# A change to a kernel

A Trainium2 kernel in raw Bass. Each change is traced through the code before it is run; then its result is given, and at the end why.

## The inputs

From the reference program:

~~~python
kernel_name = 'mk_cond_seq_d2_seqx_r4_c9cc2d'
~~~

The reference program's inputs, by name, type and shape:

~~~text
x: float32 [128, 64, 256]
itok_B_0_7: int32 [128]
itok_B_0_15: int32 [128]
L0_cond_Wi: float32 [8, 256, 1024]
L0_cond_bi: float32 [8, 1024]
L0_cond_Wo: float32 [8, 1024, 256]
L0_cond_bo: float32 [8, 256]
L0_cond_gamma: float32 [8, 256]
L0_cond_beta: float32 [8, 256]
L1_cond_down_W: float32 [64, 256]
L1_cond_down_b: float32 [64]
L1_cond_up_W: float32 [256, 64]
L1_cond_up_b: float32 [256]
L1_cond_expert_W: float32 [16, 64, 64]
L1_cond_expert_b: float32 [16, 64]
L1_cond_domain_emb: float32 [16, 64]
L1_cond_ln_gamma: float32 [256]
L1_cond_ln_beta: float32 [256]
~~~

## The kernel

This version passes the check below. Parts that the changes do not touch are left out, as marked.

~~~python
import concourse.bass as bass
from concourse import mybir
from contextlib import ExitStack
B, S, D = 128, 64, 256
E0, I = 8, 1024
E1, A = 16, 64
P = 128
KD, KI = D // P, I // P
TILES = B // 2 + E0 // 2
SLOTS = 2 * TILES
ENTRIES = E1 + 2
WCH, NCH = 512, 8
CHUNKS = E0 * NCH
QC = WCH // 2
FIRST_CHUNKS = NCH
SLOTS_W = 4
XS, HS, WS = 8.0, 8.0, 512.0
AS, CS = 8.0, 512.0
EPS0, EPS1 = 1e-12, 1e-5
LEAD = NCH
STEPS = TILES + 5
GROUP, PARTS = 32, 3
IDX_SP = 0
IDX_PE = IDX_SP + 6 * STEPS
IDX_EXP = IDX_PE + 4 * STEPS + 3
IDX_CHUNK = IDX_EXP + TILES + 2
IDX_LEN = IDX_CHUNK + E0
def build(nc, t):
    fp32, f16, i32 = mybir.dt.float32, mybir.dt.float16, mybir.dt.int32
    ALU, ACT, AX = mybir.AluOpType, mybir.ActivationFunctionType, mybir.AxisListType
    ctx = ExitStack()
    with ctx:
        def sb(name, shape, dt=fp32):
            return ctx.enter_context(nc.sbuf_tensor(name, shape, dt))
        def pb(name, shape):
            return ctx.enter_context(nc.psum_tensor(name, shape, fp32))
        def sem(name):
            return ctx.enter_context(nc.semaphore(name))
        W = [sb(f"W{c}", [P, E0, 2, 2, QC], f16) for c in range(NCH)]
        w_flat = [w[:, :, :, :, :].rearrange("p e u r q -> p (e u r q)") for w in W]
        PLACE = 2 * WCH
# ... lines 42 to 44 left out
        gb_c = sb("gb_c", [P, E0 * 2 * KD])
        lng = sb("lng", [P, D])
        lnb = sb("lnb", [P, D])
        upT = sb("upT", [P, D])
        downT = sb("downT", [P, KD, 2, A])
# ... lines 50 to 65 left out
        st1 = sb("st1", [P, 9])
        mv = sb("mv", [P, 2, 2])
        rs = sb("rs", [P, 2])
        z1 = sb("z1", [P, D])
        gb_tile = sb("gb_tile", [P, 2 * KD])
        yT = sb("yT", [P, KD, P])
        sel_tile = sb("sel_tile", [P, 4, P], f16)
        yg = sb("yg", [P, 2, D])
        a1 = sb("a1", [P, P])
        a1s = sb("a1s", [P, 2, P], f16)
# ... lines 76 to 79 left out
        def home(c, place):
            return W[c][:, place, :, :, :].rearrange("p u r q -> p (u r q)").bitcast(fp32)
        first_stage = [home(m, E0 - 2) for m in range(FIRST_CHUNKS)]
        taken = [0] * NCH
        def early(c, *shape):
            n = shape[0] if len(shape) == 1 else shape[0] * shape[1]
            a = home(c, E0 - 1)[:, taken[c]:taken[c] + n]
            taken[c] += n
            return a if len(shape) == 1 else a.rearrange("p (a b) -> p a b", b=shape[1])
        ew = [early(0, E1 // 2, A), early(1, E1 // 2, A)]
        wt = [early(2, 8, A), yg[:, :, :].rearrange("p a (b c) -> p (a b) c", c=A)]
        embb = early(3, 4, GROUP)
        oh_all = early(3, 4, GROUP)
# ... lines 93 to 99 left out
        before = early(6, SLOTS)
# ... lines 101 to 140 left out
        g_in = sem("g_in")
        ln_in = sem("ln_in")
        first_in = [sem(f"first_in{n}") for n in range(FIRST_CHUNKS)]
        w_in = [sem(f"w_in{n}") for n in range(SLOTS_W)]
# ... lines 145 to 147 left out
        CHUNK_READY, FIRST_READY, SRC_READY, TILE_READY, ALL_READY = 1, 2, 3, 4, 5
        iota_ready = sem("iota_ready")
        const_ready = sem("const_ready")
        ident_ready = sem("ident_ready")
        sort_step = sem("sort_step")
        pool_step = sem("pool_step")
        onehot_ready = sem("onehot_ready")
        counted = sem("counted")
        slots_ready = sem("slots_ready")
        src_row = sem("src_row")
        tile_rows = sem("tile_rows")
        dst_rows = sem("dst_rows")
        sel_rows = sem("sel_rows")
        cols_ready = sem("cols_ready")
        idx_ready = sem("idx_ready")
        turned = sem("turned")
        wt_ready = sem("wt_ready")
        embb_ready = sem("embb_ready")
        u_summed = sem("u_summed")
        u_ready = sem("u_ready")
        b_summed = sem("b_summed")
        b_ready = sem("b_ready")
        bo_ready = sem("bo_ready")
        parts_ready = sem("parts_ready")
        sel_ready = sem("sel_ready")
        c_round = sem("c_round")
        c_copied = sem("c_copied")
        c_hi = sem("c_hi")
        c_plain_hi = sem("c_plain_hi")
        c_plain = sem("c_plain")
        w_first_hi = sem("w_first_hi")
        w_first = sem("w_first")
        w_hi = sem("w_hi")
        w_lo = sem("w_lo")
        xhi_done = sem("xhi_done")
        x_split = sem("x_split")
        bi_done = sem("bi_done")
        s1_half = sem("s1_half")
        gelu_half = sem("gelu_half")
        hhi_half = sem("hhi_half")
        hlo_half = sem("hlo_half")
        s2_done = sem("s2_done")
        r1_done = sem("r1_done")
        st1_done = sem("st1_done")
        mv1_done = sem("mv1_done")
        rs_done = sem("rs_done")
        z1_done = sem("z1_done")
        tr_done = sem("tr_done")
        gb_done = sem("gb_done")
        yT_done = sem("yT_done")
        yg_done = sem("yg_done")
        down_done = sem("down_done")
        a1_done = sem("a1_done")
        a1_hi = sem("a1_hi")
        a1_lo = sem("a1_lo")
        sel_done = sem("sel_done")
        up_done = sem("up_done")
        r2_done = sem("r2_done")
        st2_done = sem("st2_done")
        mv2_done = sem("mv2_done")
        z2_done = sem("z2_done")
        zg_done = sem("zg_done")
        y_done = sem("y_done")
        block = ctx.enter_context(nc.Block())
        def need(eng, s, value):
            if isinstance(value, int) and value <= 0:
                return
            eng.wait_ge(s, value)
        def index(eng, at, top):
            return nc.values_load(idx[0:1, bass.ds(at, 1)], engines=[eng.engine], min_val=0, max_val=top,
                                  skip_runtime_bounds_check_because="the sorting clips every index")
        def indices(eng, at, count, top):
            return nc.values_load_multi_w_load_instructions(
                idx[0:1, bass.ds(at, count)], engines=[eng.engine], min_val=0, max_val=top,
                skip_runtime_bounds_check_because="the sorting clips every index")[1]
        HALF = [slice(0, A), slice(A, 2 * A)]
        def own(parts_n):
            return a1_own[P - parts_n:P, :].rearrange("p (b s) -> p b s", s=S)[:, 0:4:3, :]
        def exists(i):
            return not isinstance(i, int) or 0 <= i < TILES
        def run(eng, step, unroll=4, ahead=0):
            lead, mid = LEAD - ahead, CHUNKS - FIRST_CHUNKS - ahead
            for i in range(lead):
                j = i + ahead
                step(i, i % 2, i % 4, (j % NCH, (j + FIRST_CHUNKS) // NCH, j % SLOTS_W))
            tail = mid + (TILES - 2 - mid) // 4 * 4
            for begin, end, weights, times in ((lead, mid, True, unroll), (mid, tail, False, 4)):
                with eng.Fori(0, (end - begin) // times) as n:
                    i = eng.snap(n * times + begin)
                    for q in range(times):
                        step(i + q, q % 2, (begin + q) % 4,
                             (q, n + (FIRST_CHUNKS + LEAD) // NCH, (LEAD + q) % SLOTS_W) if weights else False)
            for i in range(tail, STEPS):
                step(i, i % 2, i % 4, False)
        def loads(i, parity, each):
            n = 16 * each
            return ((i - parity) // 2 + 1) * n if isinstance(i, int) else (i - parity) * (n // 2) + n
        def w_loads(i, slot_n):
            if isinstance(i, int):
                return 16 * ((i - slot_n) // SLOTS_W + 1)
            return (i - slot_n) * (16 // SLOTS_W) + 16
        FIRST_ORDER = (0, 2, 1, 3, 4, 5, 6, 7)
        @block.sync
        def _(sp):
            AHEAD = 2
            for n in range(2):
                sp.dma_start(tok_i[:, n:n + 1], t[f"itok{n}"].rearrange("(p a) -> p a", a=1)).then_inc(tok_in[n], 16)
            for n in range(2):
                sp.dma_start(ew[n][HALF[0], :, :], t["expert_W"][:, n * E1 // 2:(n + 1) * E1 // 2, :])\
                  .then_inc(expert_in, 16)
            for n in range(2):
                sp.dma_start(upT[HALF[n], :], t["up_W"]).then_inc(up_in, 16)
            for n in range(2):
                half = HALF[n]
                for k in range(KD):
                    sp.dma_start(downT[:, k, n, :], t["down_W"][k * P:k * P + P, :]).then_inc(adapter_in, 16)
                sp.dma_start(downb[half, :], t["down_b"].rearrange("(p a) -> p a", a=1)).then_inc(adapter_in, 16)
            def inside(b):
                return [nc.s_assert_within(r, 0, B - 1, skip_runtime_bounds_check_because="the sorting clips every index")
                        for r in b]
            def load_turned(b, i, parity):
                need(sp, x_split, i - 1)
                for n in range(2):
                    sp.dma_start(x_T[:, parity, :, S * n:S * n + S],
                                 t["xT"][bass.ds(b[n] * P, P), :].rearrange("p (k s) -> p k s", k=KD))\
                      .then_inc(xT_in[parity], 16)
            def load_natural(b, i, parity):
                need(sp, r1_done, i - 1)
                for n in range(2):
                    sp.dma_start(x_nat[S * n:S * n + S, parity, :], t["x"][bass.ds(b[n] * S, S), :])\
                      .then_inc(xnat_in[parity], 16)
            def load_later(j, expert, m, slot_n):
                if not isinstance(j, int) or j >= SLOTS_W:
                    sp.wait_ge(w_lo, j - (SLOTS_W - 1))
                sp.dma_start(stage[:, slot_n, :], t["w"][bass.ds((expert + m) * P, P), :]).then_inc(w_in[slot_n], 16)
            def first_chunk(place_n):
                return index(sp, IDX_CHUNK + place_n, CHUNKS - NCH)
# ... lines 285 to 293 left out
            sp.dma_start(g_t[:, :], t["gamma"].partition_broadcast(P)).then_inc(g_in, 16)
            for dst, name in ((lng, "ln_gamma"), (lnb, "ln_beta")):
                sp.dma_start(dst[:, :], t[name].partition_broadcast(P)).then_inc(ln_in, 16)
            sp.wait_ge(idx_ready, ALL_READY)
            def step(i, parity, four, weights):
                if weights:
                    if weights[0] == 0:
                        expert[0] = first_chunk(weights[1])
                    load_later(i + AHEAD, expert[0], weights[0], weights[2])
                if exists(i + 2) or exists(i - 5):
                    b = indices(sp, 6 * i + IDX_SP, 6, SLOTS - 1)
                if exists(i + 2):
                    load_turned(inside(b[2:4]), i + 2, parity)
                if exists(i - 5):
                    sp.wait_ge(y_done, i - 4)
                    for n in range(2):
                        sp.dma_start(t["out"][bass.ds(b[4 + n] * S, S), :], y[S * n:S * n + S, 1 - parity, :])\
                          .then_inc(y_out[1 - parity], 16)
                if exists(i):
                    load_natural(inside(b[0:2]), i, parity)
            run(sp, step, NCH, AHEAD)
            for n in range(2):
                sp.wait_ge(y_out[n], 16 * TILES)
        @block.gpsimd
        def _(pool):
            pool.iota(cols[:, 0:1], [[0, 1]], base=0, channel_multiplier=1,
                      allow_small_or_imprecise_dtypes=True).then_inc(iota_ready, 1)
            pool.iota(iota_g[:, :], [[1, GROUP]], base=0, channel_multiplier=0,
                      allow_small_or_imprecise_dtypes=True).then_inc(iota_ready, 1)
            pool.memset(ones[:, :], 1.0).then_inc(iota_ready, 1)
            pool.iota(below[:, :], [[1, P]], base=0, channel_multiplier=-1,
                      allow_small_or_imprecise_dtypes=True).then_inc(iota_ready, 1)
            pool.iota(iota_r[:, :], [[1, SLOTS]], base=0, channel_multiplier=0,
                      allow_small_or_imprecise_dtypes=True).then_inc(iota_ready, 1)
            pool.memset(cols[:, 1:2], 1.0).then_inc(iota_ready, 1)
            pool.memset(oh_all[:, :, :], 0.0).then_inc(iota_ready, 1)
            pool.memset(neg_half[:, 0:2], -0.5).then_inc(const_ready, 1)
            pool.memset(st1[:, 6:8], 0.0).then_inc(const_ready, 1)
            pool.memset(st1[:, 8:9], EPS0 * D).then_inc(const_ready, 1)
            pool.memset(st2[:, 6:8], 0.0).then_inc(const_ready, 1)
            pool.memset(st2[:, 8:9], EPS1 * D).then_inc(const_ready, 1)
            pool.memset(a1s[:, :, :], 0.0).then_inc(const_ready, 1)
            n_pool = [0]
            def link(ins):
                n_pool[0] += 1
                ins.then_inc(pool_step, 1)
                pool.wait_ge(pool_step, n_pool[0])
            link(pool.memset(sel9[0:E0 + 1, :, :], 0.0))
            link(pool.affine_select(out=sel9[0:E0 + 1, 0:PARTS, :], in_=sel9[0:E0 + 1, 0:PARTS, :],
                                    compare_op=ALU.not_equal, fill=1.0, base=ENTRIES,
                                    pattern=[[0, PARTS], [-1, GROUP]], channel_multiplier=1))
            link(pool.affine_select(out=sel9[0:E0 + 1, 0:PARTS, 0:ENTRIES], in_=sel9[0:E0 + 1, 0:PARTS, 0:ENTRIES],
                                    compare_op=ALU.is_ge, fill=1.0, base=E0 - 1,
                                    pattern=[[0, PARTS], [0, ENTRIES]], channel_multiplier=-1))
            link(pool.memset(embb[HALF[0], :, :], 0.0))
            link(pool.memset(parts[:, :], 0.0))
            link(pool.memset(bo_parts[:, :], 0.0))
            pool.wait_ge(emb_in, 2 * 16)
            def thrice(a):
                return a.unsqueeze(1).to_broadcast([a.shape[0], PARTS, a.shape[1]])
            link(pool.tensor_tensor(embb[HALF[0], 0:PARTS, 0:E1], thrice(exb[HALF[0], :]), thrice(emb[HALF[0], :]),
                                    ALU.add))
            link(pool.tensor_copy(embb[HALF[0], 0:PARTS, E1:E1 + 1], thrice(emb[HALF[0], 0:1])))
            pool.tensor_copy(embb[HALF[0], 0:PARTS, E1 + 1:E1 + 2], thrice(emb[HALF[0], E1 - 1:E1]))\
                .then_inc(embb_ready, 1)
            def split_rows(whole, left, half, dst):
                for n in range(PARTS):
                    high = half[:, n * D:n * D + D]
                    link(pool.tensor_copy(high, whole if n == 0 else left))
                    at = slice(GROUP * n, GROUP * n + GROUP)
                    link(pool.tensor_copy(dst[at, :], high[at, :]))
                    if n < PARTS - 1:
                        link(pool.tensor_tensor(left, whole if n == 0 else left, high, ALU.subtract))
            pool.wait_ge(b_ready, 1)
            split_rows(b_s[:, :], b_rest, b_16, bo_parts)
            pool.sem_inc(bo_ready, 1)
            pool.wait_ge(idx_ready, TILE_READY)
            pool.wait_ge(cols_in, 2 * 16)
            def gather_bi(e, i, parity):
                need(pool, gelu_half, 2 * i - 2)
                pool.tensor_copy(bi_tile[:, parity, :], bi_c[:, bass.ds(e * KI, KI)]).then_inc(bi_done, 1)
            gather_bi(index(pool, IDX_EXP, E0 - 1), 0, 0)
            def step(i, parity, four, weights):
                e_third, e_before, _, _, e_next = indices(pool, i + (IDX_EXP - 3), 5, E0 - 1)
                if exists(i - 5):
                    last = y[:, 1 - parity, :]
                    pool.wait_ge(z2_done, i - 4)
                    if isinstance(i, int) and i == 5:
                        pool.wait_ge(ln_in, 2 * 16)
                    pool.tensor_tensor(last, last, lng[:, :], ALU.mult).then_inc(zg_done, 1)
                    pool.wait_ge(zg_done, i - 4)
                    pool.tensor_tensor(last, last, lnb[:, :], ALU.add).then_inc(y_done, 1)
                if exists(i - 3):
                    if isinstance(i, int) and i == 3:
                        pool.wait_ge(g_in, 16)
                    pool.wait_ge(z1_done, i - 2)
                    pool.tensor_tensor(yg[:, 1 - parity, :], z1[:, :], g_t[:, bass.ds(e_third * D, D)], ALU.mult)\
                        .then_inc(yg_done, 1)
                both = slice(0 if exists(i - 2) else 1, 2 if exists(i - 4) else 1)
                if exists(i - 2) or exists(i - 4):
                    if exists(i - 2):
                        pool.wait_ge(mv1_done, i - 1)
                    if exists(i - 4):
                        pool.wait_ge(mv2_done, i - 3)
                    pool.tensor_tensor(rs[:, both], mv[:, both, 1], neg_half[:, both], ALU.pow).then_inc(rs_done, 1)
                if exists(i - 2):
                    need(pool, yT_done, i - 2)
                    pool.tensor_copy(gb_tile[:, :], gb_c[:, bass.ds(e_before * 2 * KD, 2 * KD)]).then_inc(gb_done, 1)
                if exists(i):
                    if isinstance(i, int) and i == 0:
                        pool.wait_ge(sel_ready, 1)
                    need(pool, up_done, i - 3)
                    pool.tensor_copy(sel_tile[:, four, :].rearrange("p (n s) -> p n s", n=2),
                                     sel[:, bass.ds(2 * i, 2)].unsqueeze(2).to_broadcast([P, 2, S]))\
                        .then_inc(sel_done, 1)
                if exists(i + 1):
                    gather_bi(e_next, i + 1, 1 - parity)
                if isinstance(i, int) and i == 1:
                    pool.wait_ge(u_ready, 1)
                    pool.wait_ge(w_first, 1)
                    split_rows(u_s[:, :], rest[:, :], part_16, parts)
                    pool.sem_inc(parts_ready, 1)
            run(pool, step)
        @block.scalar
        def _(act):
            def high(out, place_n, staged):
                return nc.scalar.activation(W[out][:, bass.ds(place_n, 1), :, 0, :],
                                            staged.rearrange("p (a u q) -> p a u q", a=1, u=2), ACT.Copy, scale=WS)
            act.dma_start(exb[HALF[0], :], t["expert_b"]).then_inc(emb_in, 16)
            act.dma_start(emb[HALF[0], :], t["emb"]).then_inc(emb_in, 16)
            act.dma_start(bo_rows, t["bo"].rearrange("(e d) -> e d", d=D)).then_inc(bo_in, 16)
            act.dma_start(rows9[0:E0, :], t["beta"].rearrange("(e d) -> e d", d=D)).then_inc(rows_in, 16)
            act.dma_start(rows9[E0:E0 + 1, :], t["up_b"].rearrange("(a d) -> a d", a=1)).then_inc(rows_in, 16)
            act.dma_start(bi_c[:, :], t["bi"]).then_inc(cols_in, 16)
            act.dma_start(gb_c[:, :], t["gb"]).then_inc(cols_in, 16)
            act.wait_ge(const_ready, 6)
            nc.scalar.activation(neg_half[:, 2:3], neg_half[:, 0:1], ACT.Gelu)
            act.wait_ge(turned, 1)
            for n in range(2):
                four = ph_flat[1][:, n * 4 * A:(n + 1) * 4 * A].rearrange("p (a b) -> p a b", b=A)
                nc.scalar.copy(wt[n].rearrange("p (a t) b -> p a t b", t=2),
                               four.unsqueeze(2).to_broadcast([P, 4, 2, A])).then_inc(wt_ready, 1)
            def copy_round(r, banks):
                for n in range(2):
                    act.wait_ge(c_round, 2 * r + n + 1)
                    nc.scalar.activation(ctab[:, 4 * r + n:4 * r + n + 3:2, 0, :],
                                         banks[n].rearrange("p (a d) -> p a d", d=D), ACT.Copy, scale=CS)\
                        .then_inc(c_hi, 1)
            act.wait_ge(b_summed, 1)
            nc.scalar.copy(b_s[:, :], ph_flat[0][:, 0:D]).then_inc(b_ready, 1)
            act.wait_ge(idx_ready, FIRST_READY)
            b = indices(act, IDX_SP, 2, B - 1)
            for n in range(2):
                act.dma_start(x_T[:, 0, :, S * n:S * n + S],
                              t["xT"][bass.ds(b[n] * P, P), :].rearrange("p (k s) -> p k s", k=KD))\
                   .then_inc(xT_in[0], 16)
            both = [ph_flat[1][:, 0:WCH], ph_flat[1][:, WCH:2 * WCH]]
            copy_round(0, both)
            def high_x(i, parity):
                act.wait_ge(xT_in[parity], loads(i, parity, 2))
                need(act, s1_half, 2 * i - 2)
                nc.scalar.activation(x_hi[:, parity, :, :], x_T[:, parity, :, :], ACT.Copy, scale=XS)\
                    .then_inc(xhi_done, 1)
# ... lines 457 to 467 left out
            def gelu(i, parity, half):
                if half == 0:
                    act.wait_ge(bi_done, i + 1)
                act.wait_ge(s1_half, 2 * i + (half + 1))
                need(act, hlo_half, 2 * i + (half - 1))
                for c in range(half * KI // 2, (half + 1) * KI // 2):
                    ins = nc.scalar.activation(h[:, c, :], p_h[parity][:, c, :], ACT.Gelu,
                                               bias=bi_tile[:, parity, c:c + 1], scale=1.0 / (XS * WS))
                ins.then_inc(gelu_half, 1)
            def high_h(i, parity, half):
                cols_h = slice(half * KI // 2, (half + 1) * KI // 2)
                act.wait_ge(gelu_half, 2 * i + (half + 1))
                nc.scalar.activation(h_hi[:, parity, cols_h, :], h[:, cols_h, :], ACT.Copy, scale=HS)\
                    .then_inc(hhi_half, 1)
            def step(i, parity, four, weights):
                if exists(i + 1):
                    high_x(i + 1, 1 - parity)
                if weights:
                    act.wait_ge(w_in[weights[2]], w_loads(i, weights[2]))
                    high(weights[0], weights[1], stage[:, weights[2], :]).then_inc(w_hi, 1)
                if exists(i - 3):
                    act.wait_ge(down_done, i - 2)
                    need(act, a1_lo, i - 3)
                    if isinstance(i, int) and i == 3:
                        act.wait_ge(adapter_in, 6 * 16)
                    nc.scalar.activation(a1[:, :], p_d[:, 0:P], ACT.Gelu, bias=downb[:, :]).then_inc(a1_done, 1)
                    act.wait_ge(a1_done, i - 2)
                    need(act, up_done, i - 3)
                    nc.scalar.activation(own(P), a1[:, :].rearrange("p (n s) -> p n s", n=2), ACT.Copy, scale=AS)\
                        .then_inc(a1_hi, 1)
                if exists(i):
                    gelu(i, parity, 0)
                    high_h(i, parity, 0)
                    gelu(i, parity, 1)
                if isinstance(i, int) and i < 2:
                    copy_round(2 + i, [p_t[:, :], p_d[:, :]])
                if exists(i - 2):
                    act.wait_ge(tr_done, i - 1)
                    act.wait_ge(gb_done, i - 1)
                    for k in range(KD):
                        ins = nc.scalar.activation(yT[:, k, :], p_t[:, k * P:k * P + P], ACT.Identity,
                                                   bias=gb_tile[:, KD + k:KD + k + 1], scale=gb_tile[:, k:k + 1])
                    ins.then_inc(yT_done, 1)
                if exists(i):
                    high_h(i, parity, 1)
            run(act, step, NCH)
        @block.vector
        def _(dve):
            n_sort = [0]
            def link(ins):
                n_sort[0] += 1
                ins.then_inc(sort_step, 1)
                dve.wait_ge(sort_step, n_sort[0])
            v = nc.vector
            def wide(a):
                return a.unsqueeze(2).to_broadcast([a.shape[0], a.shape[1], E0])
            def rows(a, n):
                return a.unsqueeze(1).to_broadcast([a.shape[0], n, a.shape[1]])
# ... lines 526 to 532 left out
            link(v.tensor_copy(tok[:, 0:1], tok_i[:, 0:1]))
            link(v.tensor_scalar(tmp[:, 0:1], tok[:, 0:1], 0.0, float(E0), ALU.is_lt, ALU.mult))
            link(v.tensor_tensor(tmp[:, 1:2], tok[:, 0:1], tmp[:, 0:1], ALU.add))
            link(v.tensor_scalar(cols[:, 3:4], tmp[:, 1:2], 0.0, float(E0 - 1), ALU.max, ALU.min))
            v.tensor_scalar(onehot[:, :], iota_e, cols[:, 3:4], None, ALU.is_equal).then_inc(onehot_ready, 1)
            dve.wait_ge(tok_in[1], 16)
            link(v.tensor_copy(tok[:, 1:2], tok_i[:, 1:2]))
            link(v.tensor_scalar(tmp[:, 2:3], tok[:, 1:2], -1.0, float(E1), ALU.max, ALU.min))
            link(v.tensor_scalar(tmp[:, 0:1], tmp[:, 2:3], 0.0, float(E1 + 1), ALU.is_lt, ALU.mult))
            link(v.tensor_scalar(tmp[:, 1:2], tmp[:, 2:3], float(E1), None, ALU.is_ge))
            link(v.tensor_tensor(tmp[:, 3:4], tmp[:, 2:3], tmp[:, 0:1], ALU.add))
            link(v.tensor_tensor(tmp[:, 2:3], tmp[:, 3:4], tmp[:, 1:2], ALU.add))
            link(v.tensor_scalar(cols[:, 2:3], tmp[:, 2:3], 2.0 * D, None, ALU.mult))
            dve.wait_ge(counted, 1)
            link(v.tensor_scalar(count_i[:, :], p_u[:, 0:E0], 1.0, None, ALU.add))
            link(v.tensor_scalar(even_i[:, :], count_i[:, :], 2 * B - 2, None, ALU.bitwise_and))
            link(v.tensor_copy(two_pairs[:, :], even_i[:, :]))
            link(v.scalar_tensor_tensor(key[:, :], two_pairs[:, :], float(E0), iota_e, ALU.mult, ALU.subtract))
            link(v.tensor_tensor(ahead[:, :, :], rows(key[:, :], E0), wide(key[:, :]), ALU.is_gt))
            link(v.tensor_reduce(place[:, :], ahead[:, :, :], AX.X, ALU.add))
            link(v.tensor_tensor(cube[0:1, :, :], rows(place[0:1, :], E0), wide(iota_e[0:1, :]), ALU.is_equal))
            link(v.tensor_tensor(cube[0:1, :, :], cube[0:1, :, :], rows(iota_e[0:1, :], E0), ALU.mult))
            link(v.tensor_reduce(ord_f[:, :], cube[0:1, :, :], AX.X, ALU.add))
            v.tensor_scalar(idx[:, IDX_CHUNK:IDX_LEN], ord_f[:, :], float(NCH), None, ALU.mult).then_inc(idx_ready, 1)
            link(v.tensor_tensor(cube[:, :, :], ahead[:, :, :], rows(two_pairs[:, :], E0), ALU.mult))
            link(v.tensor_reduce(first[:, :], cube[:, :, :], AX.X, ALU.add))
            dve.wait_ge(counted, 2)
            link(v.tensor_tensor(where[:, :], first[:, :], p_o[:, 0:E0], ALU.add))
            link(v.tensor_tensor(where[:, :], where[:, :], onehot[:, :], ALU.mult))
            link(v.tensor_reduce(slot[:, :], where[:, :], AX.X, ALU.add))
            v.tensor_scalar(at_slot[:, :], iota_r[:, :], slot[:, :], None, ALU.is_equal).then_inc(slots_ready, 1)
            v.tensor_scalar(before[:, :], iota_r[:, :], slot[:, :], None, ALU.is_gt).then_inc(cols_ready, 1)
            link(v.scalar_tensor_tensor(placed[:, :], place[:, :], float(PLACE), onehot[:, :], ALU.mult, ALU.mult))
            v.tensor_reduce(cols[:, 4:5], placed[:, :], AX.X, ALU.add).then_inc(cols_ready, 1)
            dve.wait_ge(src_row, 1)
            sp_idx = idx[:, IDX_SP:IDX_PE].rearrange("a (t r) -> a t r", r=6)
            src = p_t[0:1, 0:SLOTS].rearrange("a (t n) -> a t n", n=2)
            v.tensor_copy(sp_idx[:, 0:TILES, 0:2], src).then_inc(idx_ready, 1)
            v.tensor_copy(sp_idx[:, 0:TILES - 2, 2:4], src[:, 2:TILES, :]).then_inc(idx_ready, 1)
            iota_d = rows(iota_g[:, 0:ENTRIES], PARTS)
            v.tensor_scalar(oh_all[:, 0:PARTS, 0:ENTRIES], iota_d, tmp[:, 2:3], AS * CS, ALU.is_equal,
                            ALU.mult)\
                .then_inc(cols_ready, 1)
            v.tensor_scalar(oh_all[:, 0:PARTS, ENTRIES:ENTRIES + E0], rows(onehot[:, :], PARTS), AS * CS, None,
                            ALU.mult).then_inc(cols_ready, 1)
            dve.wait_ge(tile_rows, 1)
            pe_idx = idx[:, IDX_PE:IDX_PE + 4 * STEPS].rearrange("a (t r) -> a t r", r=4)
            v.tensor_copy(pe_idx[:, 4:TILES + 4, 2:4], p_d[0:1, 0:SLOTS].rearrange("a (t n) -> a t n", n=2))\
                .then_inc(sort_step, 1)
            by_tile = p_d[0:1, SLOTS:3 * SLOTS].rearrange("a (r t n) -> a r t n", r=2, n=2)
            v.tensor_copy(idx[:, IDX_EXP:IDX_EXP + TILES], by_tile[:, 0, :, 0]).then_inc(sort_step, 1)
            for n in range(2):
                v.tensor_copy(pe_idx[:, n:TILES + n, 1 - n], by_tile[:, 1, :, 0]).then_inc(sort_step, 1)
            n_sort[0] += 4
            dve.wait_ge(sort_step, n_sort[0])
# ... lines 588 to 590 left out
            def low_x(i, parity):
                dve.wait_ge(xhi_done, i + 1)
                v.scalar_tensor_tensor(x_lo[:, parity, :, :], x_T[:, parity, :, :], XS, x_hi[:, parity, :, :],
                                       ALU.mult, ALU.subtract).then_inc(x_split, 1)
            def low(out, place_n, staged):
                return v.scalar_tensor_tensor(W[out][:, bass.ds(place_n, 1), :, 1, :],
                                              staged.rearrange("p (a u q) -> p a u q", a=1, u=2),
                                              WS, W[out][:, bass.ds(place_n, 1), :, 0, :], ALU.mult, ALU.subtract)
            def low_round(r, banks):
                for n in range(2):
                    dve.wait_ge(c_hi, 2 * r + n + 1)
                    e = slice(4 * r + n, 4 * r + n + 3, 2)
                    v.scalar_tensor_tensor(ctab[:, e, 1, :], banks[n].rearrange("p (a d) -> p a d", d=D), CS,
                                           ctab[:, e, 0, :], ALU.mult, ALU.subtract).then_inc(c_copied, 1)
            both = [ph_flat[1][:, 0:WCH], ph_flat[1][:, WCH:2 * WCH]]
            for n, m in enumerate(FIRST_ORDER):
                if n == 2:
                    low_x(0, 0)
                dve.wait_ge(w_first_hi, n + 1)
                low(m, 0, first_stage[m]).then_inc(w_first, 1)
                if n == 3:
                    low_round(0, both)
            dve.wait_ge(c_plain_hi, 1)
            v.scalar_tensor_tensor(ctab[:, E1:ENTRIES, 1, :], rows(upT[:, :], 2), CS, ctab[:, E1:ENTRIES, 0, :],
                                   ALU.mult, ALU.subtract).then_inc(c_plain, 1)
            low_round(1, both)
            dve.wait_ge(dst_rows, 1)
            link(v.tensor_tensor(row, iota_r[0:1, :], p_u[0:1, SLOTS:2 * SLOTS], ALU.subtract))
            link(v.tensor_scalar(empty, p_u[0:1, 0:SLOTS], -1.0, 1.0, ALU.mult, ALU.add))
            link(v.scalar_tensor_tensor(row, row, float(B), empty, ALU.add, ALU.mult))
            v.tensor_tensor(sp_idx[:, 5:TILES + 5, 4:6], row.rearrange("a (t n) -> a t n", n=2),
                            p_u[0:1, 2 * SLOTS:3 * SLOTS].rearrange("a (t n) -> a t n", n=2), ALU.add)\
                .then_inc(idx_ready, 1)
            def split_h(i, parity, half):
                cols_h = slice(half * KI // 2, (half + 1) * KI // 2)
                dve.wait_ge(hhi_half, 2 * i + (half + 1))
                v.scalar_tensor_tensor(h_lo[:, parity, cols_h, :], h[:, cols_h, :], HS, h_hi[:, parity, cols_h, :],
                                       ALU.mult, ALU.subtract).then_inc(hlo_half, 1)
            def step(i, parity, four, weights):
                if isinstance(i, int) and i == 0:
                    dve.wait_ge(bo_ready, 1)
                if exists(i - 2):
                    dve.wait_ge(s2_done, i - 1)
                    dve.wait_ge(xnat_in[parity], loads(i - 2, parity, 2))
                    v.scalar_tensor_tensor(r1[:, :], p_o[:, 0:D], 1.0 / (HS * WS), x_nat[:, parity, :],
                                           ALU.mult, ALU.add).then_inc(r1_done, 1)
                    dve.wait_ge(r1_done, i - 1)
                    v.bn_stats(st1[:, 0:6], r1[:, :]).then_inc(st1_done, 1)
                    dve.wait_ge(st1_done, i - 1)
                if exists(i - 4):
                    dve.wait_ge(up_done, i - 3)
                    dve.wait_ge(yg_done, i - 3)
                    v.scalar_tensor_tensor(yg[:, parity, :], p_u[:, 0:D], 1.0 / (AS * CS), yg[:, parity, :],
                                           ALU.mult, ALU.add).then_inc(r2_done, 1)
                    dve.wait_ge(r2_done, i - 3)
                    v.bn_stats(st2[:, 0:6], yg[:, parity, :]).then_inc(st2_done, 1)
                if exists(i - 2):
                    v.bn_aggr(mv[:, 0, :], st1[:, :]).then_inc(mv1_done, 1)
                if exists(i - 4):
                    dve.wait_ge(st2_done, i - 3)
                if exists(i - 3):
                    dve.wait_ge(a1_hi, i - 2)
                    v.scalar_tensor_tensor(own(S), a1[S:P, :].rearrange("p (n s) -> p n s", n=2), AS, own(S),
                                           ALU.mult, ALU.subtract).then_inc(a1_lo, 1)
                if exists(i - 4):
                    v.bn_aggr(mv[:, 1, :], st2[:, :]).then_inc(mv2_done, 1)
                if exists(i - 1):
                    split_h(i - 1, 1 - parity, 1)
                if exists(i - 2):
                    dve.wait_ge(rs_done, i - 1)
                    need(dve, tr_done, i - 2)
                    need(dve, yg_done, i - 2)
                    v.tensor_scalar(z1[:, :], r1[:, :], mv[:, 0, 0:1], rs[:, 0:1], ALU.subtract, ALU.mult)\
                        .then_inc(z1_done, 1)
                if exists(i - 4):
                    dve.wait_ge(rs_done, i - 1)
                    if not isinstance(i, int) or i >= 6:
                        dve.wait_ge(y_out[parity], loads(i - 6, parity, 2))
                    v.tensor_scalar(y[:, parity, :], yg[:, parity, :], mv[:, 1, 0:1], rs[:, 1:2],
                                    ALU.subtract, ALU.mult).then_inc(z2_done, 1)
                if exists(i + 1):
                    low_x(i + 1, 1 - parity)
                if weights:
                    dve.wait_ge(w_hi, i + 1)
                    low(weights[0], weights[1], stage[:, weights[2], :]).then_inc(w_lo, 1)
                if exists(i):
                    split_h(i, parity, 0)
                if isinstance(i, int) and i < 2:
                    low_round(2 + i, [p_t[:, :], p_d[:, :]])
            run(dve, step, NCH)
        @block.tensor
        def _(pe):
            mm = nc.tensor.matmul
            UP_AT, DOWN_AT, TR_AT = 0, 2, 4
            PLACE_TOP, DOMAIN_TOP = (E0 - 1) * PLACE, (ENTRIES - 1) * 2 * D
            pe.wait_ge(onehot_ready, 1)
            pe.wait_ge(iota_ready, 7)
            mm(p_u[:, 0:E0], ones[:, :], onehot[:, :], start=True, stop=True).then_inc(counted, 1)
            mm(p_o[:, 0:E0], below[:, :], onehot[:, :], start=True, stop=True).then_inc(counted, 1)
            pe.wait_ge(expert_in, 2 * 16)
            pe.wait_ge(ident_ready, 1)
            for j in range(E1 // 2):
                two = ew[j // 4][HALF[0], 2 * (j % 4):2 * (j % 4) + 2, :].rearrange("p e o -> p (e o)")
                ins = nc.tensor.transpose(ph_flat[1][:, j * A:j * A + A], two, ident[HALF[0], 0:A])
            ins.then_inc(turned, 1)
            pe.wait_ge(pool_step, 3)
            pe.wait_ge(bo_in, 16)
            mm(ph_flat[0][:, 0:D], sel9[0:E0, :, :].rearrange("p a b -> p (a b)"), bo_rows, start=True, stop=True)\
                .then_inc(b_summed, 1)
            pe.wait_ge(slots_ready, 1)
            mm(p_t[0:1, 0:SLOTS], cols[:, 0:1], at_slot[:, :], start=True, stop=True).then_inc(src_row, 1)
            def c_tables(r, banks):
                for j in range(2 * r, 2 * r + 2):
                    for n in range(2):
                        both = wt[j // 4][HALF[n], 2 * (j % 4):2 * (j % 4) + 2, :].rearrange("p a b -> p (a b)")
                        ins = mm(banks[n][:, (j % 2) * D:(j % 2) * D + D], both, upT[HALF[n], :], start=True, stop=True)
                        if j == 2 * r + 1:
                            ins.then_inc(c_round, 1)
            pe.wait_ge(cols_ready, 4)
            for n, c in enumerate((2, 3, 4)):
                ins = mm(p_d[0:1, n * SLOTS:n * SLOTS + SLOTS], cols[:, c:c + 1], at_slot[:, :], start=True, stop=True)
            ins.then_inc(tile_rows, 1)
            mm(p_o[:, 0:SLOTS], oh_all.rearrange("p a b -> p (a b)"), at_slot[:, :], start=True, stop=True)\
                .then_inc(sel_rows, 1)
            mm(p_u[0:1, 0:SLOTS], cols[:, 1:2], at_slot[:, :], start=True, stop=True)
            mm(p_u[0:1, SLOTS:2 * SLOTS], cols[:, 1:2], before[:, :], start=True, stop=True)
            mm(p_u[0:1, 2 * SLOTS:3 * SLOTS], cols[:, 0:1], at_slot[:, :], start=True, stop=True).then_inc(dst_rows, 1)
            pe.wait_ge(wt_ready, 2)
            pe.wait_ge(up_in, 2 * 16)
            both = [ph_flat[1][:, 0:WCH], ph_flat[1][:, WCH:2 * WCH]]
            c_tables(0, both)
            pe.wait_ge(embb_ready, 1)
            pe.wait_ge(pool_step, 8)
            pe.wait_ge(rows_in, 2 * 16)
            mm(p_t[:, D:2 * D], embb[HALF[0], :, :].rearrange("p a b -> p (a b)"), upT[HALF[0], :],
               start=True, stop=False)
            mm(p_t[:, D:2 * D], sel9[0:E0 + 1, :, :].rearrange("p a b -> p (a b)"), rows9[0:E0 + 1, :],
               start=False, stop=True).then_inc(u_summed, 1)
            pe.wait_ge(c_copied, 2)
            c_tables(1, both)
            def first_weights(place_reg, c, k):
                chunk, at = w_flat[k * 2 + c // 4], c % 4 // 2 * WCH + c % 2 * P
                return chunk[:, bass.ds(place_reg + at, P)], chunk[:, bass.ds(place_reg + (at + QC), P)]
            def second_weights(place_reg, j):
                chunk, at = w_flat[NCH // 2 + j // 2], j % 2 * WCH
                return chunk[:, bass.ds(place_reg + at, D)], chunk[:, bass.ds(place_reg + (at + D), D)]
            def first_addresses(place_reg, cs):
                for k in range(KD):
                    for c in cs:
                        for part in first_weights(place_reg, c, k):
                            pe.lower_ap(part, for_matmul_weights=True)
            def second_addresses(place_reg, js):
                for j in js:
                    for part in second_weights(place_reg, j):
                        pe.lower_ap(part)
            def first_product(parity, place_reg, c):
                for k in range(KD):
                    hi, lo = first_weights(place_reg, c, k)
                    mm(p_h[parity][:, c, :], hi, x_hi[:, parity, k, :], start=(k == 0), stop=False)
                    mm(p_h[parity][:, c, :], hi, x_lo[:, parity, k, :], start=False, stop=False)
                    ins = mm(p_h[parity][:, c, :], lo, x_hi[:, parity, k, :], start=False, stop=(k == KD - 1))
                return ins
            def second_product(parity, place_reg, j):
                hi, lo = second_weights(place_reg, j)
                mm(p_o[:, 0:D], h_hi[:, parity, j, :], hi, start=False, stop=False)
                mm(p_o[:, 0:D], h_hi[:, parity, j, :], lo, start=False, stop=False)
                return mm(p_o[:, 0:D], h_lo[:, parity, j, :], hi, start=False, stop=(j == KI - 1))
            def step(i, parity, four, weights):
                def down():
                    pe.wait_ge(yT_done, i - 2)
                    if isinstance(i, int) and i == 3:
                        pe.wait_ge(adapter_in, 6 * 16)
                    for k in range(KD):
                        ins = mm(p_d[:, 0:P], downT[:, k, :, :], yT[:, k, :], start=(k == 0), stop=(k == KD - 1))
                    ins.then_inc(down_done, 1)
                def up():
                    if isinstance(i, int) and i == 4:
                        pe.wait_ge(parts_ready, 1)
                        pe.wait_ge(c_plain, 1)
                    need(pe, r2_done, i - 4)
                    pe.wait_ge(sel_done, i - 3)
                    mm(p_u[:, 0:D], sel_tile[:, four, :], parts[:, :], start=True, stop=False)
                    pe.wait_ge(a1_lo, i - 3)
                    for n in range(2):
                        for part in range(2):
                            ins = mm(p_u[:, 0:D], a1s[:, n, :], up_weights(n, part), start=False,
                                     stop=(n == 1 and part == 1))
                    ins.then_inc(up_done, 1)
                def transpose():
                    pe.wait_ge(z1_done, i - 1)
                    for k in range(KD):
                        ins = nc.tensor.transpose(p_t[:, k * P:k * P + P], z1[:, k * P:k * P + P], ident[:, :])
                    ins.then_inc(tr_done, 1)
                def up_weights(n, part):
                    return ctab_flat[:, bass.ds(domains[n] + part * D, D)]
# ... lines 786 to 788 left out
                if exists(i):
                    first_addresses(here, range(2))
                    pe.wait_ge(x_split, i + 1)
                    if isinstance(i, int) and i == 1:
                        pe.wait_ge(c_copied, 4)
                for c in range(KI):
                    if exists(i):
                        if isinstance(i, int) and i == 0 and c in (0, 4):
                            pe.wait_ge(w_first, c // 2 + 2)
                        if c in (1, 3, 5):
# ... lines 799 to 802 left out
                    if exists(i - 1):
                        if c in (2, 4):
                            second_addresses(there, range(2 * c - 4, 2 * c))
                    if c == UP_AT and exists(i - 4):
                        for n in range(2):
                            for part in range(2):
                                pe.lower_ap(up_weights(n, part))
                        up()
                    if c == DOWN_AT and exists(i - 3):
                        down()
                if isinstance(i, int) and i == 0:
                    pe.wait_ge(u_ready, 1)
                    pe.wait_ge(idx_ready, TILE_READY)
                    c_tables(2, [p_t[:, :], p_d[:, :]])
                if isinstance(i, int) and i == 1:
                    pe.wait_ge(c_copied, 6)
                    c_tables(3, [p_t[:, :], p_d[:, :]])
                if isinstance(i, int) and i == 2:
                    pe.wait_ge(c_copied, 8)
                if exists(i - 1):
                    if isinstance(i, int) and i == 1:
                        pe.wait_ge(w_first, FIRST_CHUNKS)
                    elif weights:
                        pe.wait_ge(w_lo, i - 1)
                    else:
                        pe.wait_ge(w_lo, CHUNKS - FIRST_CHUNKS)
                    pe.wait_ge(hlo_half, 2 * i - 1)
                    need(pe, r1_done, i - 1)
                    pe.wait_ge(sel_done, i)
                    if isinstance(i, int) and i == 1:
                        pe.wait_ge(bo_ready, 1)
                    mm(p_o[:, 0:D], sel_tile[:, (four + 3) % 4, :], bo_parts[:, :], start=True, stop=False)
                for j in range(KI):
                    if j == TR_AT and exists(i - 2):
                        transpose()
                    if exists(i - 1):
                        if j == KI // 2:
                            pe.wait_ge(hlo_half, 2 * i)
                        ins = second_product(1 - parity, there, j)
                        if j == KI - 1:
# ... lines 843 to 845 left out
def kernel(x, itok_B_0_7, itok_B_0_15, L0_cond_Wi, L0_cond_bi, L0_cond_Wo, L0_cond_bo, L0_cond_gamma,
# ... lines 847 to 879 left out
    for name, a in arrays.items():
        a = np.ascontiguousarray(a)
        fed[f"in_{name}"] = a
        t[name] = nc.dram_tensor(f"in_{name}", a.shape, mybir.dt.from_np(a.dtype), kind="ExternalInput").ap()
    t["out"] = nc.dram_tensor("out", (SLOTS * S, D), mybir.dt.float32, kind="ExternalOutput").ap()
# ... lines 885 to 888 left out
~~~

## The check

Each version is built for the chip and then run in the instruction-level simulator with its race detector on. The run must end, and the outputs must be finite and agree with the reference within bounds. A version can fail by a data race, a semaphore race, a deadlock, NaN or inf, wrong values, a read of memory that it has not written, or a refusal by the build. The simulator fills memory that was never written with NaN and refuses most reads of bytes that still belong to an earlier tile.

## Change 1, to the kernel above

~~~diff
--- before.py
+++ after.py
@@ -205,8 +205,7 @@
         r2_done = sem("r2_done")
         st2_done = sem("st2_done")
         mv2_done = sem("mv2_done")
-        z2_done = sem("z2_done")
-        zg_done = sem("zg_done")
+        t2_done = sem("t2_done")
         y_done = sem("y_done")
         block = ctx.enter_context(nc.Block())
         def need(eng, s, value):
@@ -375,18 +374,12 @@
             gather_bi(index(pool, IDX_EXP, E0 - 1), 0, 0)
             def step(i, parity, four, weights):
                 e_third, e_before, _, _, e_next = indices(pool, i + (IDX_EXP - 3), 5, E0 - 1)
-                if exists(i - 5):
-                    last = y[:, 1 - parity, :]
-                    pool.wait_ge(z2_done, i - 4)
-                    if isinstance(i, int) and i == 5:
-                        pool.wait_ge(ln_in, 2 * 16)
-                    pool.tensor_tensor(last, last, lng[:, :], ALU.mult).then_inc(zg_done, 1)
-                    pool.wait_ge(zg_done, i - 4)
-                    pool.tensor_tensor(last, last, lnb[:, :], ALU.add).then_inc(y_done, 1)
                 if exists(i - 3):
                     if isinstance(i, int) and i == 3:
                         pool.wait_ge(g_in, 16)
                     pool.wait_ge(z1_done, i - 2)
+                    pool.wait_ge(hlo_half, 2 * min(i, TILES) - 1 if isinstance(i, int) else 2 * i - 1)
+                    need(pool, y_done, i - 4)
                     pool.tensor_tensor(yg[:, 1 - parity, :], z1[:, :], g_t[:, bass.ds(e_third * D, D)], ALU.mult)\
                         .then_inc(yg_done, 1)
                 both = slice(0 if exists(i - 2) else 1, 2 if exists(i - 4) else 1)
@@ -654,6 +647,12 @@
                                            ALU.mult, ALU.subtract).then_inc(a1_lo, 1)
                 if exists(i - 4):
                     v.bn_aggr(mv[:, 1, :], st2[:, :]).then_inc(mv2_done, 1)
+                if exists(i - 4):
+                    if isinstance(i, int) and i == 4:
+                        dve.wait_ge(ln_in, 2 * 16)
+                    dve.wait_ge(mv2_done, i - 3)
+                    v.scalar_tensor_tensor(yg[:, parity, :], yg[:, parity, :], mv[:, 1, 0:1], lng[:, :],
+                                           ALU.subtract, ALU.mult).then_inc(t2_done, 1)
                 if exists(i - 1):
                     split_h(i - 1, 1 - parity, 1)
                 if exists(i - 2):
@@ -663,11 +662,12 @@
                     v.tensor_scalar(z1[:, :], r1[:, :], mv[:, 0, 0:1], rs[:, 0:1], ALU.subtract, ALU.mult)\
                         .then_inc(z1_done, 1)
                 if exists(i - 4):
+                    dve.wait_ge(t2_done, i - 3)
                     dve.wait_ge(rs_done, i - 1)
                     if not isinstance(i, int) or i >= 6:
                         dve.wait_ge(y_out[parity], loads(i - 6, parity, 2))
-                    v.tensor_scalar(y[:, parity, :], yg[:, parity, :], mv[:, 1, 0:1], rs[:, 1:2],
-                                    ALU.subtract, ALU.mult).then_inc(z2_done, 1)
+                    v.scalar_tensor_tensor(y[:, parity, :], yg[:, parity, :], rs[:, 1:2], lnb[:, :],
+                                           ALU.mult, ALU.add).then_inc(y_done, 1)
                 if exists(i + 1):
                     low_x(i + 1, 1 - parity)
                 if weights:
~~~

### Trace

1. Hunks in order.
 - Semaphores: `z2_done` and `zg_done` go, `t2_done` comes.
 - Pool step: the block at `exists(i - 5)`, which scaled and shifted `y` in place and raised `y_done`, goes. Before the `yg` write at `exists(i - 3)` there are new waits on `hlo_half` and `y_done`.
 - DVE step: after the second `bn_aggr` comes an in-place `scalar_tensor_tensor` on `yg[:, parity, :]` with `mv[:, 1, 0:1]` and `lng`, raising `t2_done`, preceded by waits on `ln_in` and `mv2_done`.
 - DVE output: a wait on `t2_done`, then `y` is written from `yg`, `rs[:, 1:2]` and `lnb`, raising `y_done`.

2. Arithmetic. Before: y = (yg - mean) * rs, then * lng, then + lnb. After: t = (yg - mean) * lng, then y = t * rs + lnb. The operand order matches the existing use `(in0 op0 scalar) op1 in1`, as in the `r1` line. The products commute, so only rounding differs. The scalars are [P, 1] and the tensors [P, D], all fp32 in SBUF starting at partition 0, which also avoids the different-quadrant hang the Trainium skill describes in the VectorE page. Legal and equal.

3. Are `lng` and `lnb` loaded in time? Both DMAs raise `ln_in` by 16, total 32. DVE waits for 32 at i = 4. `run` starts with integers 0 to 7 (LEAD 8, ahead 0), so that branch is emitted, and `lnb` is read later on the same queue. SP issues them before its steps, needing nothing of DVE step 4. Closed.

4. DVE's own chain on `yg`, at i = 4, parity 0. `r2` writes yg[0]; wait `r2_done` 1; `bn_stats` reads; wait `st2_done` 1; `bn_aggr` raises `mv2_done` to 1; wait `mv2_done` 1; t2 overwrites yg[0] and raises `t2_done` to 1; later wait `t2_done` 1, then y. Every same-engine read after write has a completion wait, which the VectorE page says removes the stale read. At i = 5 the values are 2. The last tile, i = TILES + 3 = 71, gives i - 3 = 68 = TILES. Counts match.

5. Can Pool overwrite yg while DVE still uses it? Pool step i writes yg[1 - parity] for tile i - 3. The slot's previous tile is i - 5, finished by the `y` write in DVE step i - 1, which brings `y_done` to (i - 1) - 3 = i - 4. Pool waits exactly i - 4. At i = 5: `y_done` 1, from DVE step 4. At i = 3 and 4 `need` skips it, and no earlier tile exists. `yg` also holds `wt[1]`, which PE reads up to `c_tables(3, ...)`. Pool's first write at i = 3 waits `z1_done` 1, from DVE step 2, after `low_round(3)` whose `c_hi` wait follows `c_round`. Closed.

6. Does the `hlo_half` wait ever become unreachable? Counts: DVE step 0 gives 1, step 1 gives 3, step i - 1 gives 2i - 1. Pool i = 3 wants 5, made by `split_h(2, ..., 0)` in DVE step 2. A middle i = 20 wants 39, reached in DVE step 19. At the end, step 67 gives 135 and step 68 gives 136. Pool i = 68, 69, 70 wants 2 * 68 - 1 = 135 through `min`. Loop i stays below TILES, since tail is at most TILES - 2. Reachable.

7. Does it close a cycle? DVE step i - 1 must reach `split_h(i - 1, parity, 0)`, needing `hhi_half` from Act step i - 1. That gelu needs `bi_done` i, made by Pool step i - 2, and the first products of PE step i - 1. PE's `up` then needs `sel_done` i - 4 and `a1_lo` i - 4; `down` needs `yT_done` i - 3, from Act step i - 2 with `gb_done` i - 3 from Pool step i - 2. DVE step i - 1 itself wants `yg_done` up to i - 3 and `rs_done` i - 2, both Pool step i - 1. Its `w_hi` i follows a load SP issued two steps ahead. Nothing asks for Pool step i. Part of the PE step is left out, including the line raising `s1_half`; the diff does not change it.

8. The new `y_done` path. `y_done` i - 4 comes from DVE step i - 1, which waits `rs_done` i - 2 and `y_out` for tile i - 7. SP stores tile i - 7 in its step i - 2 after `y_done` i - 6, from DVE step i - 3. SP also waits on `w_lo`, `x_split` and `r1_done` of earlier DVE steps. No loop. DVE step i then wants `yg_done` i - 2 for z1 and `rs_done` i - 1, from Pool step i, whose waits ahead of these two are met by DVE step i - 1 plus `mv1_done` and `mv2_done`; DVE raises those before asking. No cycle.

9. Waits removed with the Pool block: `z2_done` i - 4 also protected `rs[:, 1]`, which Pool rewrites at step i while the DVE output op of step i - 1 reads it. For i up to 70, `y_done` i - 4 replaces it. At i = 71, `exists(68)` is false, so neither new wait is issued, yet `both` is slice(1, 2) and rs[:, 1] is written. Is the step-70 read still open? Pool waits `mv2_done` 68, raised by the `bn_aggr` of DVE step 71. That follows the step-70 `y` op on DVE, with `r2`, `bn_stats` and their waits between. The PSUM page calls VectorE's queue strict FIFO and says engine-attached updates fire on completion. The hazard is a read before a later write, and `mv2_done` is raised on completion by an op later on the reader's queue, so the `mv2_done` wait orders it. The kernel likewise raises `yT_done` only on the last of two activations.

10. `mv[:, 1, :]`: t2 and Pool's pow both read it. The next `bn_aggr` follows `t2_done` and the `rs_done` i - 1 wait of the same DVE step. `y[parity]`: the `y_out` wait stays before the write, and SP reads after `y_done` i - 4. At i = 6 DVE waits loads(0, 0, 2) = 32 for tile 0. Both closed.

11. Semaphore races and leftovers. `y_done`, `t2_done` and `hlo_half` are each raised by DVE alone, in order. The printed code has no other use of `z2_done` or `zg_done`. One semaphore fewer is allocated and no buffer grows.

12. Weighing. No fault was found. The riskiest access is Pool's last rewrite of `rs[:, 1]` at i = 71, without a `y_done` wait; `pool.wait_ge(mv2_done, i - 3)` closes it through DVE's order. The reused yg slot is closed by `need(pool, y_done, i - 4)`. The forecast is a pass, with small remaining doubt on how the detector treats that last `rs` write.

Verdict before the run: it passes the check (chance of passing: 88 in 100).

### Result

The version passed the check. It also gave the right result on a Trainium2 chip.

## Why change 1 passed

A near version failed with a data race:

~~~text
RaceCondition: Single-core race (core 0)
WRITE(yg) without proper synchronization with prior op READ(yg) which is DVE instruction #983, but this WRITE is only synchronized with DVE instructions through #982.
Prior Instruction I-4992 : DVE TensorScalarPtr wait:S[y_out0]>=1024 out=[dt.float32@y_set:[[512, 128], [1, 256]]] in=[dt.float32@yg_set:[[512, 128], [1, 256]], dt.float32@rs_set+1:[[2, 128], [1, 1]], dt.float32@lnb_set:[[256, 128], [1, 256]]] op0=AluOpType.mult reverse0=False op1=AluOpType.add reverse1=False apply_transpose=False is_tensor_scalar_addr=False is_scalar_tensor_tensor=True is_tensor_tensor_scan=False negate_second_output=False  update:S[y_done]++1
[cut]
~~~

From that version to this one:

~~~diff
--- before.py
+++ after.py
@@ -380,5 +380,5 @@
                     pool.wait_ge(z1_done, i - 2)
                     pool.wait_ge(hlo_half, 2 * min(i, TILES) - 1 if isinstance(i, int) else 2 * i - 1)
-                    need(pool, t2_done, i - 5)
+                    need(pool, y_done, i - 4)
                     pool.tensor_tensor(yg[:, 1 - parity, :], z1[:, :], g_t[:, bass.ds(e_third * D, D)], ALU.mult)\
                         .then_inc(yg_done, 1)
@@ -664,4 +664,5 @@
                 if exists(i - 4):
                     dve.wait_ge(t2_done, i - 3)
+                    dve.wait_ge(rs_done, i - 1)
                     if not isinstance(i, int) or i >= 6:
                         dve.wait_ge(y_out[parity], loads(i - 6, parity, 2))
~~~

The place most easily broken is the reuse of a `yg` slot near the end. Pool step i writes `yg[:, 1 - parity, :]`, which the DVE `y` op of step i - 1 has just read.

While i is at most TILES = 68, `hlo_half` at 2i - 1 already orders this. It is raised by `split_h(i - 1, parity, 0)` in DVE step i - 1, after that `y` op. From i = 69 the `min` caps the wait at 135, which DVE step 67 raises, so it no longer covers step 68.

The near version's message names a `y` op waiting on `y_out0` for 1024. `loads` gives 1024 for tile 62, so this is DVE step 68, reading slot 0. Pool step 69 writes that slot. Its `t2_done` wait there asked for 64, met in DVE step 67. Its `z1_done` wait asked for 67, raised in step 68 by the `z1` op issued just before the `y` op: likely #982, with `y` as #983.

`need(pool, y_done, i - 4)` asks for 65 at i = 69, which is raised by that very `y` op. The rule, shown by the message and the code: a write by another engine must be synchronized with the reading engine's instructions through the last reader, for example by a wait on an increment by that reader or by a compute op later on its engine. The one `hlo_half` wait does so only up to i = 68.

The trace in hindsight. The forecast was right. Step 5 decided it: the slot's previous tile is i - 5, its last read is the `y` op of DVE step i - 1, and `y_done` then stands at i - 4, exactly what Pool waits for. Step 6 recorded the cap at 135 for i = 68, 69 and 70 but only for reachability, not that `hlo_half` stops protecting `yg` from i = 69. Step 7 noted that the line raising `s1_half` is left out; the pass settles that no hang arises in the simulator, and the chip run gave the right result. The doubt in step 12, on the `rs` write at i = 71 ordered through `mv2_done`, is settled for the detector, which raised nothing.

To carry over. When a consumer moves to another engine and a buffer slot's release rests on a semaphore count clamped for the tail, run the last trips by hand and check that the awaited increment comes from the slot's last reader or later on its queue, not from an op just before it.
